# A change to a kernel

A Trainium2 kernel in raw Bass. Each change is traced through the code before it is run; then its result is given, and at the end why.

## The inputs

The reference program's inputs, by name, type and shape:

~~~text
L0_attn_x: float32 [8, 512, 128]
L0_attn_Wg: float32 [128, 128]
L0_attn_bg: float32 [128]
L0_attn_Wi: float32 [128, 128]
L0_attn_bi: float32 [128]
L0_attn_A: float32 [128]
L0_attn_Bp: float32 [128]
L0_attn_Cp: float32 [128]
L0_attn_Dp: float32 [128]
L0_attn_gamma: float32 [128]
L0_attn_beta: float32 [128]
L0_attn_Wfg: float32 [128, 128]
L0_attn_bfg: float32 [128]
L0_attn_Wfu: float32 [128, 128]
L0_attn_bfu: float32 [128]
L0_attn_Wfd: float32 [128, 128]
L0_attn_bfd: float32 [128]
L0_attn_Wo: float32 [128, 128]
L0_attn_bo: float32 [128]
L0_ffn_Wg: float32 [128, 12]
L0_ffn_Wup: float32 [12, 128, 512]
L0_ffn_bup: float32 [12, 512]
L0_ffn_Wdown: float32 [12, 512, 128]
L0_ffn_bdown: float32 [12, 128]
~~~

## The kernel

This version passes the check below. Parts that the changes do not touch are left out, as marked.

~~~python
from contextlib import ExitStack
import concourse.bass as bass
from concourse import mybir
F32 = mybir.dt.float32
BF16 = mybir.dt.bfloat16
F32R = mybir.dt.float32r
U32 = mybir.dt.uint32
I32 = mybir.dt.int32
ALU = mybir.AluOpType
ACT = mybir.ActivationFunctionType
AX = mybir.AxisListType
P = 128
D = 128
HID = 512
E = 12
K = 3
T = 4096
NH = 2
NT = T // P // NH
NQ = NT // 4
NTL = (K * NT * P + E * (P - 1)) // P
# ... lines 22 to 34 stand in the diff
class Queues:
    def __init__(self, sems):
        self.sem = sems
        self.q = {e: [] for e in sems}
        self.n = {e: 0 for e in sems}
        self.landed = {}
    def op(self, e, fn, *waits):
        self.n[e] += 1
        self.q[e].append((waits, fn, self.sem[e], 1))
        return self.sem[e], self.n[e]
    def dma(self, e, fn, sem, *waits):
        self.landed[sem.name] = self.landed.get(sem.name, 0) + 16
        self.q[e].append((waits, fn, sem, 16))
        return sem, self.landed[sem.name]
    def do(self, e, fn, *waits):
        self.q[e].append((waits, fn, None, 0))
    def wait(self, e, *waits):
        self.q[e].append((waits, None, None, 0))
    def emit(self, e, eng):
        seen = {}
        for waits, fn, sem, by in self.q[e]:
# ... lines 56 to 59 left out
            if fn is not None:
                i = fn(eng)
                if sem is not None:
                    i.then_inc(sem, by)
def macaron_kernel(nc, a, out):
    with ExitStack() as ctx:
        def sb(name, shape, dt=F32):
            return ctx.enter_context(nc.sbuf_tensor(name, shape, dt))
# ... lines 68 to 106 stand in the diff
            x.done = []
            chains.append(x)
        V = [sb(f"V{h}", [P, NT, 8]) for h in range(NH)]
# ... lines 110 to 171 stand in the diff
            t_v = dma("act", lambda e, n=n: e.dma_start(wat[n][:], a["attn_" + n]), s_v)
        t_v = dma("act", lambda e: e.dma_start(boB[:], a["attn_bo"].rearrange("(o d) -> o d", o=1).to_broadcast([P, D])), s_v)
        t = op("pool", lambda e: e.memset(ident[:], 0.0))
        t_id = op("pool", lambda e: e.affine_select(out=ident[:], in_=ident[:], compare_op=ALU.not_equal, fill=1.0,
                                                    base=0, pattern=[[-1, P]], channel_multiplier=1), t)
# ... lines 177 to 219 stand in the diff
        def bank():
            b = turn[0] % len(side_banks)
# ... lines 222 to 231 stand in the diff
                    i = e.bn_stats(c.st6[:, j, :], src[j])
                return i
            def aggr(e):
                for j in range(4):
# ... lines 236 to 239 left out
            t = op("dve", lambda e: e.tensor_scalar(c.v1[:], c.mv[:, :, 1], eps, None, ALU.add), t)
# ... lines 241 to 248 left out
            def scale(e):
# ... lines 250 to 253 left out
        def turn4(src, ready):
            b, ps, free = bank()
            def go(e):
                for j in range(4):
                    i = e.transpose(ps[:, j * P:(j + 1) * P], src[j], ident[:])
                return i
            return b, ps, op("pe", go, t_id, *ready, *free)
        def side_mm(w, rhs, ready):
            b, ps, free = bank()
# ... lines 263 to 269 stand in the diff
            tc = op("act", lambda e, ps=ps: e.activation(c.sT[:], ps[:], ACT.Copy), t)
            bank_free[b] = [tc]
            yield 0
            b, lg, free = bank()
            def logits(e):
                for j in range(4):
                    i = e.matmul(lg[:, j * E:(j + 1) * E], c.sT[:, j * P:(j + 1) * P], wgate[:], start=True, stop=True)
                return i
            t = op("pe", logits, tc, t_wg, *free)
            t = op("dve", lambda e: e.tensor_copy(c.L[:], lg[:, 0:4 * E].rearrange("p (t e) -> p t e", e=E)), t)
            bank_free[b] = [t]
            v = V[h][:, 4 * q:4 * q + 4, :]
            def maxes(e):
                for j in range(4):
                    i = e.max(v[:, j, :], c.L[:, j, :])
                return i
            def idxs(e):
# ... lines 287 to 304 stand in the diff
            b, ct, free = bank()
            def count(e):
                m = c.M[:, :, :].rearrange("p t e -> p (t e)")
                e.matmul(ct[:, 0:4 * E], LT[:], m, start=True, stop=True)
                for j in range(3):
                    e.matmul(ct[:, (j + 1) * E:4 * E].rearrange("p (t e) -> p t e", e=E), ones[:],
                             c.M[:, j:j + 1, :].to_broadcast([P, 3 - j, E]),
# ... lines 312 to 315 left out
            tp = op("pe", count, t, t_lt, *free)
            yield 0
            before = cap[:] if q == 0 else RC[h][:, (q - 1) % 2, :]
            t = op("dve", lambda e: e.tensor_tensor(
# ... lines 320 to 343 stand in the diff
        def route_tail(h):
            last = RC[h][:, (NQ - 1) % 2, :]
# ... lines 346 to 387 stand in the diff
                    skip_runtime_bounds_check_because=COUNTS)
                regs[("pad", h)] = v
# ... lines 390 to 401 stand in the diff
        def flat(x):
# ... lines 403 to 409 stand in the diff
            def size(g):
                return min(4, NTL - 4 * g)
            def registers(e, name, table, m, top):
                n, h, g = groups[m]
                def go(eng):
                    _, v = nc.values_load_multi_w_load_instructions(
                        table[h][0:1, 4 * g:4 * g + size(g)], engines=(eng.engine,), min_val=0, max_val=top,
                        skip_runtime_bounds_check_because=COUNTS)
                    for j in range(size(g)):
                        regs[(name, m, j)] = v[j]
                Q.do(e, go, t_tab[h])
            def load(m):
                n, h, g = groups[m]
                registers("sp", "row", eR, m, E * CAP - P)
                for j in range(size(g)):
                    t_x_in[m] = dma("sp", lambda e, j=j: e.dma_start(
                        xl[m % 2][:, j, :], xs[h][bass.ds(regs[("row", m, j)], P), :]),
                        s_xl[m % 2], *t_scat[h], t_pad[h], *xl_free[m % 2])
            def turn_x(m):
                n, h, g = groups[m]
# ... lines 430 to 448 stand in the diff
                hi, lo = xTh[m % 2][:, j * P:(j + 1) * P], xTl[m % 2][:, j * P:(j + 1) * P]
                def go(e):
                    r = regs[("w", m, j)]
# ... lines 452 to 472 stand in the diff
                m, h, k = tiles[i]
                g, j, b = k // 4, k % 4, i % NB
                n = size(g)
# ... lines 476 to 494 stand in the diff
            for i in range(len(tiles) + 4):
                if i < len(tiles):
                    m, h, k = tiles[i]
                    up(i)
                    if k % 4 == 0:
                        if m + 2 < len(groups):
                            load(m + 2)
                        if m + 1 < len(groups):
                            turn_x(m + 1)
                if 2 <= i < len(tiles) + 2:
                    turn_h(i - 2)
# ... lines 506 to 538 stand in the diff
            tx = op("act", lambda e, ps=ps: e.activation(c.sT[:], ps[:], ACT.Copy), t)
            bank_free[b] = [tx]
            yield 0
            def gated(wa, ba, bah, wb, bb, ready):
                b, ps, t = side_mm(wat[wa], c.sT, ready)
                tt = op("act", lambda e: e.activation(c.tg[:], ps[:], ACT.Tanh, bias=bah[:, 0:1], scale=0.5), t)
                ta = op("act", lambda e: e.activation(c.ag[:], ps[:], ACT.Identity, bias=vec[ba][:, 0:1]))
                bank_free[b] = [ta]
                b2, ps2, t2 = side_mm(wat[wb], c.sT, ready)
                yield 0
# ... lines 549 to 561 stand in the diff
            yield 4.5
            b, ps, t = turn4(xrq, [t])
            tx = op("act", lambda e, ps=ps: e.activation(c.sT[:], ps[:], ACT.Identity, bias=vec["beta"][:, 0:1],
                                                         scale=vec["gamma"][:, 0:1]), t)
            bank_free[b] = [tx]
# ... lines 567 to 573 stand in the diff
            b, po, free = bank()
            def outp(e):
                for j in range(4):
                    i = e.matmul(po[:, j * P:(j + 1) * P], c.sT[:, j * P:(j + 1) * P], wat["Wo"][:], start=True, stop=True)
                return i
# ... lines 579 to 585 stand in the diff
            bank_free[b] = [t]
            t = op("dve", lambda e: e.tensor_tensor(Xf, Xf, tmp, ALU.add), t)
            tokX[g] = [t]
# ... lines 589 to 595 stand in the diff
            yield from route_quad(c, h, q)
        class Steps:
            def __init__(self):
                self.now, self.vector, self.live = 0.0, 0.0, []
            def add(self, gen):
                self.live.append([self.now, gen])
            def tick(self):
                self.now += TILE
                for x in list(self.live):
                    if x[0] <= self.now:
                        work = next(x[1], None)
                        if work is None:
                            self.live.remove(x)
                        elif work:
                            self.vector = max(self.vector, self.now) + work * SLOW
                            x[0] = self.vector + LATE
                        else:
                            x[0] = self.now + TILE
        def side(h):
# ... lines 615 to 630 stand in the diff
        def first(h):
            st = Steps()
            q = 0
            while q < NQ or st.live:
                if q < NQ and len(st.live) < NC:
                    st.add(route_quad(chains[q % NC], h, q))
# ... lines 637 to 661 stand in the diff
        main = ffn(experts)
        for work in beside:
            for _ in range(NTL - AHEAD):
# ... lines 665 to 667 left out
            for _ in range(AHEAD):
# ... lines 669 to 671 left out
        Q.wait("sp", t_out[-1])
        block = ctx.enter_context(nc.Block())
        @block.sync
        def _(e):
            Q.emit("sp", e)
        @block.tensor
        def _(e):
            Q.emit("pe", e)
        @block.vector
        def _(e):
            Q.emit("dve", e)
        @block.scalar
        def _(e):
            Q.emit("act", e)
        @block.gpsimd
        def _(e):
# ... lines 688 to 707 left out
~~~

## The check

Each version is built for the chip and then run in the instruction-level simulator with its race detector on. The run must end, and the outputs must be finite and agree with the reference within bounds. A version can fail by a data race, a semaphore race, a deadlock, NaN or inf, wrong values, a read of memory that it has not written, or a refusal by the build. The simulator fills memory that was never written with NaN and refuses most reads of bytes that still belong to an earlier tile. The race detector takes semaphore waits and drains, with what follows from them, as order. Queue order serves between TensorE's matmuls and transposes, except in the row-tile case below; on another engine it does not order a compute instruction's write after an earlier compute instruction's read, whatever the distance. It also counts as data races, when nothing orders them, two engines on one PSUM bank and 32-partition quadrant, reads included; two matmuls from different row tiles of one tiling mode into one bank and quadrant; and two Pool instructions in which different Q7 cores both read or both write the same 16 partitions, the cores being counted from each operand's start partition. A wait on an engine's compute instruction covers its earlier compute instructions. Most reads of SBUF or PSUM bytes last written under another tensor's name are refused, padding included.

## Change 1, to the kernel above

~~~diff
--- before.py
+++ after.py
@@ -22,13 +22,15 @@
 NG = (NTL + 3) // 4
 CAP = NT * P + P
 NC = 3
-NYG = 12
+DX = D + 4
+OUTSIDE = 1.0e5
 NB = 3
-START = 6
-STRIDE = 6
-TILE = 2.3
-SLOW = 1.2
-LATE = 1.0
+NGB = 2
+START = 4
+STRIDE = 4
+TILE = 2.2
+SLOW = 0.8
+LATE = 0.4
 AHEAD = 8
 LAG = 5
 RSQRT_SEED = float(0x5F3759DF)
@@ -68,39 +70,40 @@
         def sem(name):
             return ctx.enter_context(nc.semaphore(name))
         psum = [ctx.enter_context(nc.psum_tensor(f"ps{i}", [P, 512], F32)) for i in range(8)]
-        xs = [nc.dram_tensor(f"xs{h}", [E * CAP, D], F32, kind="Internal").ap() for h in range(NH)]
-        ys = [nc.dram_tensor(f"ys{h}", [NTL * P, D], F32, kind="Internal").ap() for h in range(NH)]
+        xs = [nc.dram_tensor(f"xs{h}", [E * CAP, DX], F32, kind="Internal").ap() for h in range(NH)]
+        yk = [nc.dram_tensor(f"yk{h}", [K * NT * P, D], F32, kind="Internal").ap() for h in range(NH)]
         WH, WL = sb("WH", [P, E, HID], F32R), sb("WL", [P, E, HID], F32R)
-        WD = sb("WD", [P, E, HID])
-        B3, D3 = sb("B3", [3, E, HID], BF16), sb("D3", [3, E, D], BF16)
-        one3 = sb("one3", [3, P], BF16)
+        DH, DL = sb("DH", [P, E, HID], F32R), sb("DL", [P, E, HID], F32R)
+        B3 = sb("B3", [3 * E, HID + D], BF16)
+        sel = sb("sel", [3 * E, E, P], BF16)
         X = sb("X", [P, NH * NT, D])
-        XN = [sb(f"XN{h}", [P, NT, D]) for h in range(NH)]
+        XN = [sb(f"XN{h}", [P, NT, DX]) for h in range(NH)]
         wgate = sb("wgate", [P, E])
         wat = {n: sb("w_" + n, [P, D]) for n in ("Wg", "Wi", "Wfg", "Wfu", "Wfd", "Wo")}
         vec = {n: sb("v_" + n, [P, 1]) for n in
                ("bg", "bi", "A", "Bp", "Cp", "Dp", "gamma", "beta", "bfg", "bfu", "bfd")}
         bgh, bfgh, cB, cD, bc = (sb(n, [P, 1]) for n in ("bgh", "bfgh", "cB", "cD", "bc"))
         boB = sb("boB", [P, D])
-        Arep = sb("Arep", [P, 512])
         ident = sb("ident", [P, P])
         LT = sb("LT", [P, P], BF16)
         ones = sb("ones", [P, P], BF16)
         io12i, io12 = sb("io12i", [P, E], I32), sb("io12", [P, E])
         capi, cap = sb("capi", [P, E], I32), sb("cap", [P, E])
         ioci, ioc = sb("ioci", [P, NT], I32), sb("ioc", [P, NT])
-        iotli, iotl = sb("iotli", [1, NTL], I32), sb("iotl", [1, NTL])
+        iotli, iotl = sb("iotli", [P, NTL], I32), sb("iotl", [P, NTL])
+        toki = sb("toki", [P, NT], I32)
         one12 = sb("one12", [P, E])
-        zero = sb("zero", [P, D])
+        pad = sb("pad", [P, DX])
         class Chain:
             pass
         chains = []
         for c in range(NC):
             x = Chain()
-            x.sT, x.tg, x.ag, x.u2 = (sb(f"{n}{c}", [P, 512]) for n in ("sT", "tg", "ag", "u2"))
+            x.sT, x.tg, x.ag = (sb(f"{n}{c}", [P, 512]) for n in ("sT", "tg", "ag"))
             x.st6, x.mv = sb(f"st6{c}", [P, 4, 6]), sb(f"mv{c}", [P, 4, 2])
             x.v1, x.nr, x.na, x.nb = (sb(f"{n}{c}", [P, 4]) for n in ("v1", "nr", "na", "nb"))
-            x.L, x.IX, x.IF = sb(f"L{c}", [P, 4, E]), sb(f"IX{c}", [P, 4, 8], U32), sb(f"IF{c}", [P, 4, K])
+            x.L, x.IX = sb(f"L{c}", [P, 4, E]), sb(f"IX{c}", [P, 4, 8], U32)
+            x.OH = sb(f"OH{c}", [P, K, 4, E], BF16)
             x.M01, x.M = sb(f"M01{c}", [P, 4, E]), sb(f"M{c}", [P, 4, E], BF16)
             x.SL2, x.tk = sb(f"SL2{c}", [P, 4, E]), sb(f"tk{c}", [P, K, 4, E])
             x.SLF = sb(f"SLF{c}", [P, K, 4])
@@ -110,62 +113,63 @@
         dV, eV = sb("dV", [P, NT, K]), sb("eV", [P, NT, K])
         sV, rV = sb("sV", [P, NT]), sb("rV", [P, NT])
         WK = [sb(f"WK{h}", [P, NT, K]) for h in range(NH)]
-        OH = [sb(f"OH{h}", [P, K, NT, E], BF16) for h in range(NH)]
         SX = [sb(f"SX{h}", [P, K, NT], U32) for h in range(NH)]
-        SXF = [sb(f"SXF{h}", [P, K, NT]) for h in range(NH)]
-        SY = [sb(f"SY{h}", [P, K, NT], U32) for h in range(NH)]
         RC = [sb(f"RC{h}", [P, 2, E]) for h in range(NH)]
         cnt, nte, end, base, dlt, enl = (sb(n, [P, E]) for n in ("cnt", "nte", "end", "base", "dlt", "enl"))
-        gt = sb("gt", [P, E, NT])
-        tky, SYF = sb("tky", [P, K, NT, E]), sb("SYF", [P, K, NT])
-        ie, EF, RF = (sb(n, [1, NTL]) for n in ("ie", "EF", "RF"))
-        ge, oe = sb("ge", [1, NTL, E]), sb("oe", [1, NTL, E])
+        ie, RF = sb("ie", [P, NTL]), sb("RF", [1, NTL])
+        EF = [sb(f"EF{h}", [P, NTL]) for h in range(NH)]
+        PEN = [sb(f"PEN{h}", [P, NTL]) for h in range(NH)]
         eW = [sb(f"eW{h}", [1, NTL], U32) for h in range(NH)]
         eD = [sb(f"eD{h}", [1, NTL], U32) for h in range(NH)]
         eR = [sb(f"eR{h}", [1, NTL], U32) for h in range(NH)]
         eP = [sb(f"eP{h}", [1, E], U32) for h in range(NH)]
-        xl = [sb(f"xl{i}", [P, 4, D]) for i in range(2)]
+        xl = [sb(f"xl{i}", [P, 4, DX]) for i in range(2)]
         xTh = [sb(f"xTh{i}", [P, 512], F32R) for i in range(2)]
         xTl = [sb(f"xTl{i}", [P, 512], F32R) for i in range(2)]
-        G = [sb(f"G{i}", [P, 512]) for i in range(NB)]
-        hT = [sb(f"hT{i}", [P, 512]) for i in range(NB)]
+        G = [sb(f"G{i}", [P, 512]) for i in range(NGB)]
+        hTh = [sb(f"hTh{i}", [P, 512], F32R) for i in range(NB)]
+        hTl = [sb(f"hTl{i}", [P, 512], F32R) for i in range(NB)]
         Ys = [sb(f"Ys{i}", [P, 4, D]) for i in range(2)]
-        YG = sb("YG", [P, NYG, D])
+        eq, dk, dr = sb("eq", [P, 4, 2]), sb("dk", [P, 4]), sb("dr", [P, 4])
+        row = [sb(f"row{i}", [P, 4], U32) for i in range(4)]
+        YG = sb("YG", [P, K, 4 * D])
+        yf = YG[:, :, :].rearrange("p k n -> p (k n)")
+        ge = yf[:, 0:NTL * E].rearrange("p (i e) -> p i e", e=E)
+        gt = yf[:, NTL * E:NTL * E + E * NT].rearrange("p (e t) -> p e t", t=NT)
         s_eng = {e: sem("s_" + e) for e in ("pe", "dve", "act", "pool")}
         Q = Queues({**s_eng, "sp": s_eng["pe"]})
         op, dma = Q.op, Q.dma
         s_x = [sem(f"s_x{i}") for i in range(NH * NQ)]
         s_w, s_wg, s_v, s_br, s_b3 = (sem(n) for n in ("s_w", "s_wg", "s_v", "s_br", "s_b3"))
-        s_up = [sem(f"s_up{i}") for i in range(6)]
+        s_up, s_dn = [sem(f"s_up{i}") for i in range(4)], [sem(f"s_dn{i}") for i in range(4)]
         s_pad = [sem(f"s_pad{h}") for h in range(NH)]
         s_xl = [sem(f"s_xl{i}") for i in range(2)]
-        s_ys = [sem(f"s_ys{i}") for i in range(2)]
+        s_yk = [sem(f"s_yk{i}") for i in range(8)]
         s_sc = [sem(f"s_sc{h}") for h in range(NH)]
-        s_yg = [sem(f"s_yg{i}") for i in range(NYG)]
+        s_yg = [sem(f"s_yg{i}") for i in range(12)]
         s_out = sem("s_out")
         xv = a["x"].rearrange("b s d -> (b s) d").rearrange("(t p) d -> p t d", p=P)
         ov = out.rearrange("b s d -> (b s) d").rearrange("(t p) d -> p t d", p=P)
         t_x = {}
-        for q in range(NH * NQ):
-            t_x[q] = dma("sp", lambda e, q=q: e.dma_start(X[:, 4 * q:4 * q + 4, :], xv[:, 4 * q:4 * q + 4, :]), s_x[q])
+        def load_x(q):
+            t_x[q] = dma("sp", lambda e: e.dma_start(X[:, 4 * q:4 * q + 4, :], xv[:, 4 * q:4 * q + 4, :]), s_x[q])
+        for q in range(NQ):
+            load_x(q)
             if q == 0:
                 t_wg = dma("sp", lambda e: e.dma_start(wgate[:], a["ffn_Wg"]), s_wg)
-        stage = [G[0], G[1], G[2], hT[0], hT[1], hT[2]]
-        yf = YG[:, :, :].rearrange("p s d -> p (s d)")
         br = [yf[0:E, 0:HID + D], yf[0:E, HID + D:2 * (HID + D)], yf[0:E, 0:HID + D]]
-        bp = [x[0:E, :].bitcast(BF16)[:, 0:HID + D] for x in (chains[2].tg, chains[2].ag, chains[2].u2)]
+        bp = [x[0:E, :].bitcast(BF16)[:, 0:HID + D] for x in (chains[1].tg, chains[1].ag, chains[2].tg)]
         t_br = dma("sp", lambda e: e.dma_start(br[0][:, 0:HID], a["ffn_bup"]), s_br)
         t_br = dma("sp", lambda e: e.dma_start(br[0][:, HID:HID + D], a["ffn_bdown"]), s_br)
-        t_up, stage_free = {}, {}
-        def load_up(x):
-            t_up[x] = dma("sp", lambda e: e.dma_start(stage[x % 6][:], a["ffn_Wup"][x]), s_up[x % 6],
-                          *stage_free.get(x - 6, []))
-        for x in range(6):
-            load_up(x)
+        t_up, t_dn = {}, {}
         for x in range(E):
-            t_w = dma("sp", lambda e, x=x: e.dma_start(
-                WD[:, x, :].rearrange("p (c d) -> p c d", d=D),
-                a["ffn_Wdown"][x].rearrange("(c p) d -> p c d", p=P)), s_w)
+            t_up[x // 3] = dma("sp", lambda e, x=x: e.dma_start(WL[:, x, :].bitcast(F32), a["ffn_Wup"][x]), s_up[x // 3])
+        for x in range(E):
+            t_dn[x // 3] = dma("sp", lambda e, x=x: e.dma_start(
+                DL[:, x, :].bitcast(F32).rearrange("p (c d) -> p c d", d=D),
+                a["ffn_Wdown"][x].rearrange("(c p) d -> p c d", p=P)), s_dn[x // 3])
+        for q in range(NQ, NH * NQ):
+            load_x(q)
         for n in vec:
             t_v = dma("act", lambda e, n=n: e.dma_start(vec[n][:], a["attn_" + n].rearrange("(p o) -> p o", o=1)), s_v)
         for n in wat:
@@ -177,43 +181,49 @@
         op("pool", lambda e: e.iota(io12i[:], [[1, E]], base=0, channel_multiplier=0))
         op("pool", lambda e: e.iota(capi[:], [[CAP, E]], base=0, channel_multiplier=0))
         op("pool", lambda e: e.iota(ioci[:], [[P, NT]], base=0, channel_multiplier=0))
-        ti = op("pool", lambda e: e.iota(iotli[:], [[1, NTL]], base=0, channel_multiplier=0))
+        op("pool", lambda e: e.iota(iotli[:], [[1, NTL]], base=0, channel_multiplier=0))
+        ti = op("pool", lambda e: e.iota(toki[:], [[P, NT]], base=0, channel_multiplier=1))
         t = op("pool", lambda e: e.memset(LT[:], 1.0))
         t = op("pool", lambda e: e.affine_select(out=LT[:], in_=LT[:], compare_op=ALU.is_gt, fill=0.0,
                                                  base=0, pattern=[[1, P]], channel_multiplier=-1), t)
-        op("pool", lambda e: e.memset(one3[:], 1.0))
+        t = op("pool", lambda e: e.memset(sel[:], 0.0))
+        for n in range(3):
+            t = op("pool", lambda e, n=n: e.affine_select(
+                out=sel[:], in_=sel[:], compare_op=ALU.not_equal, fill=1.0, base=-E * n, pattern=[[-1, E], [0, P]],
+                channel_multiplier=1), t)
         t_lt = op("pool", lambda e: e.memset(ones[:], 1.0))
         op("dve", lambda e: e.memset(one12[:], 1.0))
-        t_zero = op("dve", lambda e: e.memset(zero[:], 0.0))
+        t = op("dve", lambda e: e.memset(pad[:], 0.0))
+        t_padrow = op("dve", lambda e: e.memset(pad[:, DX - 1:DX], OUTSIDE), t)
+        for h in range(NH):
+            op("dve", lambda e, h=h: e.tensor_copy(XN[h][:, :, DX - 1], toki[:]), ti)
         op("dve", lambda e: e.tensor_copy(io12[:], io12i[:]), ti)
         op("dve", lambda e: e.tensor_copy(cap[:], capi[:]))
         op("dve", lambda e: e.tensor_copy(ioc[:], ioci[:]))
         t_cst = op("dve", lambda e: e.tensor_copy(iotl[:], iotli[:]))
         def split_weights():
-            for x in range(E):
-                t = op("act", lambda e, x=x: e.activation(WH[:, x, :], stage[x % 6][:], ACT.Copy), t_up[x])
-                t = op("dve", lambda e, x=x: e.tensor_tensor(WL[:, x, :], stage[x % 6][:], WH[:, x, :].bitcast(F32),
-                                                             ALU.subtract), t, t_up[x])
-                stage_free[x] = [t]
-                if x + 6 < E:
-                    load_up(x + 6)
-            t_split = t
+            for hi, lo, there in ((WH, WL, t_up), (DH, DL, t_dn)):
+                for g in range(4):
+                    h3, l3 = hi[:, 3 * g:3 * g + 3, :], lo[:, 3 * g:3 * g + 3, :]
+                    t = op("act", lambda e, h3=h3, l3=l3: e.activation(h3, l3.bitcast(F32), ACT.Copy), there[g])
+                    t = op("dve", lambda e, h3=h3, l3=l3: e.tensor_tensor(l3, l3.bitcast(F32), h3.bitcast(F32),
+                                                                          ALU.subtract), t)
+            return t
+        def split_biases():
+            t = None
             for n in range(3):
-                t = op("dve", lambda e, n=n: e.tensor_copy(bp[n], br[n]), t_br, t)
+                t = op("dve", lambda e, n=n: e.tensor_copy(bp[n], br[n]), t_br, *([t] if t else []))
+                t_b3 = dma("sp", lambda e, n=n: e.dma_start(B3[n * E:n * E + E, :], bp[n]), s_b3, t)
                 if n < 2:
-                    t2 = op("dve", lambda e, n=n: e.tensor_tensor(br[n + 1], br[n], bp[n], ALU.subtract), t)
-                dma("sp", lambda e, n=n: e.dma_start(B3[n:n + 1, :, :], bp[n][:, 0:HID]), s_b3, t)
-                t_b3 = dma("sp", lambda e, n=n: e.dma_start(D3[n:n + 1, :, :], bp[n][:, HID:HID + D]), s_b3, t)
-                t = t2
-            return t_split, t_b3
+                    t = op("dve", lambda e, n=n: e.tensor_tensor(br[n + 1], br[n], bp[n], ALU.subtract), t)
+            yg_free[0] = yg_free[1] = yg_free[2] = [t]
+            return t_b3
         def attn_consts():
             op("dve", lambda e: e.tensor_scalar(bgh[:], vec["bg"][:], 0.5, None, ALU.mult), t_v)
             op("dve", lambda e: e.tensor_scalar(bfgh[:], vec["bfg"][:], 0.5, None, ALU.mult))
             op("dve", lambda e: e.tensor_scalar(cD[:], vec["Dp"][:], 0.5, None, ALU.mult))
             t = op("dve", lambda e: e.tensor_tensor(bc[:], vec["Bp"][:], vec["Cp"][:], ALU.mult))
-            op("dve", lambda e: e.tensor_scalar(cB[:], bc[:], 0.5, None, ALU.mult), t)
-            t = op("dve", lambda e: e.memset(Arep[:], 0.0))
-            return op("dve", lambda e: e.tensor_scalar(Arep[:], Arep[:], vec["A"][:, 0:1], None, ALU.add), t)
+            return op("dve", lambda e: e.tensor_scalar(cB[:], bc[:], 0.5, None, ALU.mult), t)
         side_banks = psum[5:8]
         bank_free = [[] for _ in side_banks]
         turn = [0]
@@ -222,10 +232,11 @@
             turn[0] += 1
             return b, side_banks[b], bank_free[b]
         tokX = {g: [t_x[g]] for g in range(NH * NQ)}
-        tokSX, tokSY = [[], []], [[], []]
+        tokWK = [[], []]
         tokRC, t_tab, t_scat, t_load = [[], []], [None, None], [[], []], [[], []]
         t_ys, t_gat = [[], []], [[], []]
         t_pad = [None, None]
+        yg_free = [[] for _ in range(4 * K)]
         def norm_rows(c, src, dst, eps, ready, dst_free=()):
             def stats(e):
                 for j in range(4):
@@ -263,7 +274,7 @@
             return b, ps, op("pe", lambda e: e.matmul(ps[:], w[:], rhs[:], start=True, stop=True), *ready, *free)
         def route_quad(c, h, q):
             g = h * NQ + q
-            dst = [XN[h][:, 4 * q + j, :] for j in range(4)]
+            dst = [XN[h][:, 4 * q + j, 0:D] for j in range(4)]
             t_xn = norm_rows(c, [X[:, 4 * g + j, :] for j in range(4)], dst, 1e-5, tokX[g] + c.done, t_scat[h])
             yield 4.5
             b, ps, t = turn4(dst, [t_xn])
@@ -287,18 +298,19 @@
                 for j in range(4):
                     i = e.max_index(c.IX[:, j, :], v[:, j, :], c.L[:, j, :])
                 return i
-            t = op("dve", maxes, t, *tokSY[h])
+            t = op("dve", maxes, t, *tokWK[h])
             t = op("dve", idxs, t)
-            t = op("dve", lambda e: e.tensor_copy(c.IF[:], c.IX[:, :, 0:K]), t)
+            who = XN[h][:, 4 * q:4 * q + 4, D:D + K]
+            t = t_who = op("dve", lambda e: e.tensor_copy(who, c.IX[:, :, 0:K]), t)
             yield 1.5
-            oh = [OH[h][:, k, 4 * q:4 * q + 4, :] for k in range(K)]
+            oh = [c.OH[:, k, :, :] for k in range(K)]
             def hot(e):
                 for k in range(K):
-                    i = e.tensor_tensor(oh[k], c.IF[:, :, k:k + 1].to_broadcast([P, 4, E]),
+                    i = e.tensor_tensor(oh[k], who[:, :, k:k + 1].to_broadcast([P, 4, E]),
                                         io12[:, :].rearrange("p (o e) -> p o e", o=1).to_broadcast([P, 4, E]),
                                         ALU.is_equal)
                 return i
-            t = op("dve", hot, t, t_cst, *tokSY[h])
+            t = op("dve", hot, t, t_cst, *tokWK[h])
             t = op("dve", lambda e: e.tensor_tensor(c.M01[:], oh[0], oh[1], ALU.add), t)
             t = op("dve", lambda e: e.tensor_tensor(c.M[:], c.M01[:], oh[2], ALU.add), t)
             yield 1.0
@@ -320,24 +332,23 @@
                 c.SL2[:], ct[:, 0:4 * E].rearrange("p (t e) -> p t e", e=E),
                 before.rearrange("p (o e) -> p o e", o=1).to_broadcast([P, 4, E]), ALU.add), tp, *tokRC[h])
             tokRC[h] = [op("dve", lambda e: e.tensor_tensor(RC[h][:, q % 2, :], ct[:, 4 * E:5 * E], before, ALU.add),
-                           *tokRC[h], *tokSY[h])]
+                           *tokRC[h], *tokWK[h])]
             bank_free[b] = list(tokRC[h])
             t = op("dve", lambda e: e.tensor_tensor(
                 c.tk[:, :, :, :].rearrange("p k t e -> p k (t e)"),
-                OH[h][:, :, 4 * q:4 * q + 4, :].rearrange("p k t e -> p k (t e)"),
+                c.OH[:, :, :, :].rearrange("p k t e -> p k (t e)"),
                 c.SL2[:, :, :].rearrange("p t e -> p (t e)").rearrange("p (o n) -> p o n", o=1).to_broadcast([P, K, 4 * E]),
                 ALU.mult), t)
-            t = op("dve", lambda e: e.tensor_reduce(SXF[h][:, :, 4 * q:4 * q + 4], c.tk[:], AX.X, ALU.add), t, *tokSY[h])
-            t = op("dve", lambda e: e.tensor_copy(SX[h][:, :, 4 * q:4 * q + 4], SXF[h][:, :, 4 * q:4 * q + 4]), t,
+            t = op("dve", lambda e: e.tensor_reduce(c.SLF[:], c.tk[:], AX.X, ALU.add), t, *tokWK[h])
+            t = op("dve", lambda e: e.tensor_copy(SX[h][:, :, 4 * q:4 * q + 4], c.SLF[:]), t,
                    *t_scat[h])
-            tokSX[h] = [t]
             c.done = [t]
             for j in range(4):
                 for k in range(K):
                     x = dma("pool", lambda e, j=j, k=k: e.indirect_dma_start(
                         xs[h], bass.IndirectOffsetOnAxis(SX[h][:, k, 4 * q + j:4 * q + j + 1], 0),
                         XN[h][:, 4 * q + j, :], None, bounds_check=E * CAP - 1, oob_is_err=False),
-                        s_sc[h], t, t_xn, *t_load[h])
+                        s_sc[h], t, t_xn, t_who, *t_load[h])
             if q == NQ - 1:
                 t_scat[h] = [x]
             yield 1.5
@@ -346,42 +357,40 @@
             t = op("dve", lambda e: e.tensor_tensor(cnt[:], last, cap[:], ALU.subtract), *tokRC[h])
             op("dve", lambda e: e.tensor_copy(eP[h][:], last[0:1, :]))
             t = op("dve", lambda e: e.tensor_tensor(
-                gt[:], cnt[:, :].rearrange("p (e o) -> p e o", o=1).to_broadcast([P, E, NT]),
-                ioc[:, :].rearrange("p (o t) -> p o t", o=1).to_broadcast([P, E, NT]), ALU.is_gt), t)
-            t = op("dve", lambda e: e.tensor_reduce(nte[:], gt[:], AX.X, ALU.add), t)
+                gt, cnt[:, :].rearrange("p (e o) -> p e o", o=1).to_broadcast([P, E, NT]),
+                ioc[:, :].rearrange("p (o t) -> p o t", o=1).to_broadcast([P, E, NT]), ALU.is_gt), t, *yg_free[0], *yg_free[1])
+            t = op("dve", lambda e: e.tensor_reduce(nte[:], gt, AX.X, ALU.add), t)
             t = op("dve", lambda e: e.tensor_tensor_scan(end[:], one12[:], nte[:], 0.0, ALU.mult, ALU.add), t)
             op("dve", lambda e: e.tensor_scalar(enl[:], end[:], -1.0, None, ALU.add), t)
             t = op("dve", lambda e: e.tensor_tensor(base[:], end[:], nte[:], ALU.subtract), t)
             td = op("dve", lambda e: e.scalar_tensor_tensor(dlt[:], base[:], float(P), cap[:], ALU.mult, ALU.subtract), t)
-            t = op("dve", lambda e: e.tensor_scalar(ie[:], iotl[:], enl[0:1, E - 1:E], None, ALU.min), td)
+            t = op("dve", lambda e: e.tensor_scalar(ie[:], iotl[:], enl[:, E - 1:E], None, ALU.min), td)
+            op("dve", lambda e: e.tensor_scalar(PEN[h][:], iotl[:], enl[:, E - 1:E], OUTSIDE, ALU.is_gt, ALU.mult))
             t = op("dve", lambda e: e.tensor_tensor(
-                ge[:], ie[:, :].rearrange("p (i o) -> p i o", o=1).to_broadcast([1, NTL, E]),
-                end[0:1, :].rearrange("p (o e) -> p o e", o=1).to_broadcast([1, NTL, E]), ALU.is_ge), t)
-            t = op("dve", lambda e: e.tensor_reduce(EF[:], ge[:], AX.X, ALU.add), t)
-            op("dve", lambda e: e.tensor_scalar(eW[h][:], EF[:], float(HID), None, ALU.mult), t)
-            op("dve", lambda e: e.tensor_scalar(eD[h][:], EF[:], float(D), None, ALU.mult))
+                ge, ie[:, :].rearrange("p (i o) -> p i o", o=1).to_broadcast([P, NTL, E]),
+                end[:, :].rearrange("p (o e) -> p o e", o=1).to_broadcast([P, NTL, E]), ALU.is_ge), t)
+            t = op("dve", lambda e: e.tensor_reduce(EF[h][:], ge, AX.X, ALU.add), t)
+            op("dve", lambda e: e.tensor_scalar(eW[h][:], EF[h][0:1, :], float(HID), None, ALU.mult), t)
+            op("dve", lambda e: e.tensor_scalar(eD[h][:], EF[h][0:1, :], float(D), None, ALU.mult))
             t = op("dve", lambda e: e.tensor_tensor(
-                oe[:], EF[:, :].rearrange("p (i o) -> p i o", o=1).to_broadcast([1, NTL, E]),
+                ge[0:1], EF[h][0:1, :].rearrange("p (i o) -> p i o", o=1).to_broadcast([1, NTL, E]),
                 io12[0:1, :].rearrange("p (o e) -> p o e", o=1).to_broadcast([1, NTL, E]), ALU.is_equal), t)
             t = op("dve", lambda e: e.tensor_tensor(
-                ge[:], oe[:], dlt[0:1, :].rearrange("p (o e) -> p o e", o=1).to_broadcast([1, NTL, E]), ALU.mult), t)
-            t = op("dve", lambda e: e.tensor_reduce(RF[:], ge[:], AX.X, ALU.add), t)
-            t_tab[h] = op("dve", lambda e: e.scalar_tensor_tensor(eR[h][:], ie[:], float(P), RF[:], ALU.mult, ALU.subtract), t)
+                ge[0:1], ge[0:1], dlt[0:1, :].rearrange("p (o e) -> p o e", o=1).to_broadcast([1, NTL, E]), ALU.mult), t)
+            t = op("dve", lambda e: e.tensor_reduce(RF[:], ge[0:1], AX.X, ALU.add), t)
+            yg_free[0] = yg_free[1] = [t]
+            t_tab[h] = op("dve", lambda e: e.scalar_tensor_tensor(eR[h][:], ie[0:1, :], float(P), RF[:], ALU.mult,
+                                                                  ALU.subtract), t)
             yield 7
-            t = op("dve", lambda e: e.tensor_tensor(
-                tky[:, :, :, :].rearrange("p k t e -> p (k t) e"), OH[h][:, :, :, :].rearrange("p k t e -> p (k t) e"),
-                dlt[:, :].rearrange("p (o e) -> p o e", o=1).to_broadcast([P, K * NT, E]), ALU.mult), td)
             t2 = op("dve", lambda e: e.tensor_tensor(
                 dV[:], V[h][:, :, 0:K], V[h][:, :, 0:1].to_broadcast([P, NT, K]), ALU.subtract))
             t2 = op("act", lambda e: e.activation(eV[:], dV[:], ACT.Exp), t2)
             yield 1.5
             t2 = op("dve", lambda e: e.tensor_reduce(sV[:], eV[:], AX.X, ALU.add), t2)
             t2 = op("dve", lambda e: e.reciprocal(rV[:], sV[:]), t2)
-            op("dve", lambda e: e.scalar_tensor_tensor(
+            tokWK[h] = [op("dve", lambda e: e.scalar_tensor_tensor(
                 WK[h][:], eV[:], 0.5, rV[:, :].rearrange("p (t o) -> p t o", o=1).to_broadcast([P, NT, K]),
-                ALU.mult, ALU.mult), t2)
-            t = op("dve", lambda e: e.tensor_reduce(SYF[:], tky[:], AX.X, ALU.add), t)
-            tokSY[h] = [op("dve", lambda e: e.tensor_tensor(SY[h][:], SYF[:], SXF[h][:], ALU.add), t, *t_gat[h])]
+                ALU.mult, ALU.mult), t2)]
             def pads(e):
                 _, v = nc.values_load_multi_w_load_instructions(
                     eP[h][0:1, :], engines=(e.engine,), min_val=0, max_val=E * CAP - P,
@@ -390,12 +399,14 @@
             Q.do("sp", pads, t_tab[h])
             for x in range(E):
                 t_pad[h] = dma("sp", lambda e, x=x: e.dma_start(
-                    xs[h][bass.ds(regs[("pad", h)][x], P), :], zero[:]), s_pad[h], t_zero, *t_load[h])
+                    xs[h][bass.ds(regs[("pad", h)][x], P), :], pad[:]), s_pad[h], t_padrow, *t_load[h])
             yield 1.5
         COUNTS = "worked out on the chip from counts of at most a half's tokens"
         regs = {}
-        xl_free, xT_free, H_free, Ys_free = ([[], []] for _ in range(4))
-        G_free, hT_free = ([[] for _ in range(NB)] for _ in range(2))
+        xl_free, xT_free, H_free = ([[], []] for _ in range(3))
+        Ys_free = [[] for _ in range(8)]
+        t_row = {}
+        G_free, hT_free = [[] for _ in range(NGB)], [[] for _ in range(NB)]
         XT_free, HT_free, Y_free = [], [], []
         xT_ready = [None, None]
         t_G, t_hT = {}, {}
@@ -403,7 +414,7 @@
             return x[:, :, :].rearrange("p e n -> p (e n)")
         def ffn(halves):
             HB, HTB, XTB, YB = psum[0:2], psum[2], psum[3], psum[4]
-            UH, UL, DN, UB, DB = (flat(x) for x in (WH, WL, WD, B3, D3))
+            UH, UL, VH, VL, SEL = (flat(x) for x in (WH, WL, DH, DL, sel))
             t_x_in = {}
             groups = [(n, h, g) for n, h in enumerate(halves) for g in range(NG)]
             tiles = [(m, h, 4 * g + j) for m, (n, h, g) in enumerate(groups) for j in range(min(4, NTL - 4 * g))]
@@ -430,19 +441,31 @@
                 w = size(g) * P
                 def go(e):
                     for j in range(size(g)):
-                        i = e.transpose(XTB[:, j * P:(j + 1) * P], xl[m % 2][:, j, :], ident[:])
+                        i = e.transpose(XTB[:, j * P:(j + 1) * P], xl[m % 2][:, j, 0:D], ident[:])
                     return i
                 t = op("pe", go, t_x_in[m], *XT_free)
                 xl_free[m % 2] = [t]
                 if g == NG - 1:
                     t_load[h] = [t]
+                k = size(g)
+                t_r = op("dve", lambda e: e.tensor_tensor(
+                    eq[:, 0:k, :], xl[m % 2][:, 0:k, D + 1:D + K],
+                    EF[h][:, 4 * g:4 * g + k].rearrange("p (j o) -> p j o", o=1).to_broadcast([P, k, 2]),
+                    ALU.is_equal), t_x_in[m], t_tab[h])
+                t_r = op("dve", lambda e: e.scalar_tensor_tensor(dk[:, 0:k], eq[:, 0:k, 1], 2.0, eq[:, 0:k, 0],
+                                                                 ALU.mult, ALU.add), t_r)
+                t_r = op("dve", lambda e: e.scalar_tensor_tensor(
+                    dr[:, 0:k], dk[:, 0:k], float(NT * P), xl[m % 2][:, 0:k, DX - 1], ALU.mult, ALU.add), t_r)
+                t_row[m] = op("dve", lambda e: e.tensor_tensor(row[m % 4][:, 0:k], dr[:, 0:k], PEN[h][:, 4 * g:4 * g + k],
+                                                               ALU.add), t_r, *sum(Ys_free[4 * (m % 2):4 * (m % 2) + 4], []))
+                xl_free[m % 2].append(t_r)
                 t = op("act", lambda e: e.activation(xTh[m % 2][:, 0:w], XTB[:, 0:w], ACT.Copy), t, *xT_free[m % 2])
                 t = op("dve", lambda e: e.tensor_tensor(
                     xTl[m % 2][:, 0:w], XTB[:, 0:w], xTh[m % 2][:, 0:w].bitcast(F32), ALU.subtract), t)
                 XT_free[:] = [t]
                 xT_ready[m % 2] = t
                 registers("pe", "w", eW, m, HID * (E - 1))
-                registers("pe", "d", eD, m, D * (E - 1))
+                registers("pe", "d", eD, m, P * (E - 1))
             def up(i):
                 m, h, k = tiles[i]
                 j, b = k % 4, i % 2
@@ -452,21 +475,22 @@
                     e.matmul(HB[b][:], hi, UH[:, bass.ds(r, HID)], start=True, stop=False)
                     e.matmul(HB[b][:], hi, UL[:, bass.ds(r, HID)], start=False, stop=False)
                     e.matmul(HB[b][:], lo, UH[:, bass.ds(r, HID)], start=False, stop=False)
-                    return e.matmul(HB[b][:], one3[:], UB[:, bass.ds(r, HID)], start=False, stop=True)
-                t = op("pe", go, xT_ready[m % 2], t_w, t_split, t_b3, t_lt, *H_free[b])
+                    return e.matmul(HB[b][:], SEL[:, bass.ds(regs[("d", m, j)], P)], B3[:, 0:HID], start=False, stop=True)
+                t = op("pe", go, xT_ready[m % 2], t_split, t_b3[0], t_lt, *H_free[b])
                 xT_free[m % 2] = [t]
-                t = op("act", lambda e: e.activation(G[i % NB][:], HB[b][:], ACT.Gelu), t, *G_free[i % NB])
+                t = op("act", lambda e: e.activation(G[i % NGB][:], HB[b][:], ACT.Gelu), t, *G_free[i % NGB])
                 H_free[b] = [t]
                 t_G[i] = t
             def turn_h(i):
                 b = i % NB
                 def go(e):
                     for c in range(4):
-                        x = e.transpose(HTB[:, c * P:(c + 1) * P], G[b][:, c * P:(c + 1) * P], ident[:])
+                        x = e.transpose(HTB[:, c * P:(c + 1) * P], G[i % NGB][:, c * P:(c + 1) * P], ident[:])
                     return x
                 t = op("pe", go, t_G[i], *HT_free)
-                G_free[b] = [t]
-                t = op("act", lambda e: e.activation(hT[b][:], HTB[:], ACT.Copy), t, *hT_free[b])
+                G_free[i % NGB] = [t]
+                t = op("act", lambda e: e.activation(hTh[b][:], HTB[:], ACT.Copy), t, *hT_free[b])
+                t = op("dve", lambda e: e.tensor_tensor(hTl[b][:], HTB[:], hTh[b][:].bitcast(F32), ALU.subtract), t)
                 HT_free[:] = [t]
                 t_hT[i] = t
             def down(i):
@@ -476,19 +500,21 @@
                 def go(e):
                     r = regs[("w", m, j)]
                     for c in range(4):
-                        e.matmul(YB[:, 0:P], hT[b][:, c * P:(c + 1) * P], DN[:, bass.ds(r + c * P, P)],
-                                 start=(c == 0), stop=False)
-                    return e.matmul(YB[:, 0:P], one3[:], DB[:, bass.ds(regs[("d", m, j)], D)], start=False, stop=True)
+                        hi, lo, at = hTh[b][:, c * P:(c + 1) * P], hTl[b][:, c * P:(c + 1) * P], bass.ds(r + c * P, P)
+                        e.matmul(YB[:, 0:P], hi, VH[:, at], start=(c == 0), stop=False)
+                        e.matmul(YB[:, 0:P], hi, VL[:, at], start=False, stop=False)
+                        e.matmul(YB[:, 0:P], lo, VH[:, at], start=False, stop=False)
+                    return e.matmul(YB[:, 0:P], SEL[:, bass.ds(regs[("d", m, j)], P)], B3[:, HID:HID + D], start=False, stop=True)
                 t = op("pe", go, t_hT[i], *Y_free)
                 hT_free[b] = [t]
-                t = op("act", lambda e: e.activation(Ys[m % 2][:, j, :], YB[:, 0:P], ACT.Copy), t, *Ys_free[m % 2])
+                y = 4 * (m % 2) + j
+                t = op("act", lambda e: e.activation(Ys[m % 2][:, j, :], YB[:, 0:P], ACT.Copy), t, *Ys_free[y])
                 Y_free[:] = [t]
-                if j == n - 1:
-                    ysv = ys[h].rearrange("(t p) d -> p t d", p=P)
-                    Ys_free[m % 2] = [dma("act", lambda e: e.dma_start(
-                        ysv[:, 4 * g:4 * g + n, :], Ys[m % 2][:, 0:n, :]), s_ys[m % 2], t, *t_gat[h])]
-                    if g == NG - 1:
-                        t_ys[h] = Ys_free[0] + Ys_free[1]
+                Ys_free[y] = [dma("pool", lambda e: e.indirect_dma_start(
+                    yk[h], bass.IndirectOffsetOnAxis(row[m % 4][:, j:j + 1], 0), Ys[m % 2][:, j, :], None,
+                    bounds_check=K * NT * P - 1, oob_is_err=False), s_yk[y], t, t_row[m], *t_gat[h])]
+                if k == NTL - 1:
+                    t_ys[h] = sum(Ys_free, [])
             load(0)
             turn_x(0)
             load(1)
@@ -506,33 +532,34 @@
                 if i >= 4:
                     down(i - 4)
                 yield
-        yg_free = [[] for _ in range(NYG)]
+        bufs = [YG[:, k, :] for k in range(K)]
+        bufs += [x[:, :, :].rearrange("p t n -> p (t n)")[:, k * 512:k * 512 + 512] for x in XN for k in range(K)]
+        bufs += [x[:] for x in (chains[0].sT, chains[0].tg, chains[0].ag)]
+        bufs = [x.rearrange("p (t d) -> p t d", t=4) for x in bufs]
         t_in = {}
-        def gather(h, q):
-            for k in range(K):
-                for j in range(4):
-                    s = (12 * q + 4 * k + j) % NYG
-                    t_in[(q, k, j)] = dma("pool", lambda e, k=k, j=j, s=s: e.indirect_dma_start(
-                        YG[:, s, :], None, ys[h], bass.IndirectOffsetOnAxis(SY[h][:, k, 4 * q + j:4 * q + j + 1], 0),
-                        bounds_check=NTL * P - 1, oob_is_err=False), s_yg[s], *t_ys[h], *tokSY[h], *yg_free[s])
-            t_gat[h] = [t_in[(q, k, j)] for k in range(K) for j in range(4)]
-        def combine(h, q):
+        def load_y(h, q, s, k):
+            b = K * s + k
+            src = yk[h].rearrange("(k t p) d -> k p t d", k=K, p=P)[k]
+            t_in[(h, q, k)] = b, dma("sp", lambda e: e.dma_start(bufs[b], src[:, 4 * q:4 * q + 4, :]),
+                                     s_yg[b], *t_ys[h], *yg_free[b])
+            t_gat[h] = [t_in[(h, x, y)][1] for x in range(q + 1) for y in range(K) if (h, x, y) in t_in]
+        def combine(h, q, reload):
             g = h * NQ + q
             ts = tokX[g]
             for k in range(K):
+                b, t = t_in[(h, q, k)]
                 now = []
                 for j in range(4):
-                    s = (12 * q + 4 * k + j) % NYG
-                    x = op("dve", lambda e, k=k, j=j, s=s: e.scalar_tensor_tensor(
-                        X[:, 4 * g + j, :], YG[:, s, :], WK[h][:, 4 * q + j, k:k + 1], X[:, 4 * g + j, :],
-                        ALU.mult, ALU.add), t_in[(q, k, j)], *(ts if k == 0 else [ts[j]]))
-                    yg_free[s] = [x]
-                    now.append(x)
-                ts = now
+                    now.append(op("dve", lambda e, k=k, j=j, b=b: e.scalar_tensor_tensor(
+                        X[:, 4 * g + j, :], bufs[b][:, j, :], WK[h][:, 4 * q + j, k:k + 1], X[:, 4 * g + j, :],
+                        ALU.mult, ALU.add), t, *tokWK[h], *(ts if k == 0 else [ts[j]])))
+                ts = yg_free[b] = now
+                if reload and q + 1 < NQ:
+                    load_y(h, q + 1, 0, k)
             tokX[g] = ts
         def attn(c, g):
             h, q = g // NQ, g % NQ
-            xrq = [XN[h][:, 4 * q + j, :] for j in range(4)]
+            xrq = [XN[h][:, 4 * q + j, 0:D] for j in range(4)]
             t = norm_rows(c, [X[:, 4 * g + j, :] for j in range(4)], xrq, 1e-5, tokX[g] + c.done, t_scat[h])
             yield 4.5
             b, ps, t = turn4(xrq, [t])
@@ -549,13 +576,14 @@
                 t = op("dve", lambda e: e.scalar_tensor_tensor(c.ag[:], ps2[:], vec[bb][:, 0:1], c.ag[:], ALU.add,
                                                                ALU.mult), t2, ta)
                 bank_free[b2] = [t]
-                return op("dve", lambda e: e.scalar_tensor_tensor(c.u2[:], c.tg[:], 1.0, c.ag[:], ALU.add, ALU.mult), t, tt)
+                return op("dve", lambda e: e.scalar_tensor_tensor(c.tg[:], c.tg[:], 1.0, c.ag[:], ALU.add, ALU.mult), t, tt)
             tu = yield from gated("Wg", "bg", bgh, "Wi", "bi", [tx, t_v, t_acst])
-            tw = op("act", lambda e: e.activation(c.ag[:], c.u2[:], ACT.Copy, scale=cD[:, 0:1]), tu)
-            t = op("dve", lambda e: e.tensor_tensor_scan(c.tg[:], Arep[:], c.u2[:], 0.0, ALU.mult, ALU.add), tu)
-            t = op("dve", lambda e: e.scalar_tensor_tensor(c.tg[:], c.tg[:], cB[:, 0:1], c.ag[:], ALU.mult, ALU.add), t, tw)
+            tw = op("act", lambda e: e.activation(c.ag[:], c.tg[:], ACT.Copy, scale=cD[:, 0:1]), tu)
+            t = op("dve", lambda e: e.tensor_tensor_scan(c.sT[:], vec["A"][:, 0:1].to_broadcast([P, 512]), c.tg[:], 0.0,
+                                                               ALU.mult, ALU.add), tu)
+            t = op("dve", lambda e: e.scalar_tensor_tensor(c.sT[:], c.sT[:], cB[:, 0:1], c.ag[:], ALU.mult, ALU.add), t, tw)
             yield 3.0
-            b, ps, t = turn4([c.tg[:, j * P:(j + 1) * P] for j in range(4)], [t])
+            b, ps, t = turn4([c.sT[:, j * P:(j + 1) * P] for j in range(4)], [t])
             yield 0
             t = norm_rows(c, [ps[:, j * P:(j + 1) * P] for j in range(4)], xrq, 1e-3, [t])
             bank_free[b] = [t]
@@ -567,7 +595,7 @@
             yield 0
             tu = yield from gated("Wfg", "bfg", bfgh, "Wfu", "bfu", [tx])
             yield 1.4
-            b, ps, t = side_mm(wat["Wfd"], c.u2, [tu])
+            b, ps, t = side_mm(wat["Wfd"], c.tg, [tu])
             to = op("act", lambda e, ps=ps: e.activation(c.sT[:], ps[:], ACT.Identity, bias=vec["bfd"][:, 0:1], scale=0.5), t)
             bank_free[b] = [to]
             yield 0
@@ -579,7 +607,7 @@
             t = op("pe", outp, to, *free)
             yield 0
             Xf = X[:, 4 * g:4 * g + 4, :]
-            tmp = c.tg[:, :].rearrange("p (t d) -> p t d", d=D)
+            tmp = c.ag[:, :].rearrange("p (t d) -> p t d", d=D)
             t = op("dve", lambda e: e.tensor_tensor(
                 tmp, po[:, :].rearrange("p (t d) -> p t d", d=D),
                 boB[:, :].rearrange("p (o d) -> p o d", o=1).to_broadcast([P, 4, D]), ALU.add), t)
@@ -589,7 +617,7 @@
             c.done = [t]
         def chain(h, q):
             c = chains[q % NC]
-            combine(h, q)
+            combine(h, q, True)
             yield 3.3
             yield from attn(c, h * NQ + q)
             yield 1.0
@@ -615,16 +643,17 @@
             for _ in range(LAG):
                 yield
             st = Steps()
-            gather(h, 0)
+            for k in range(K):
+                load_y(h, 0, 0, k)
             n = q = 0
+            started = []
             while q < NQ or st.live:
                 n += 1
-                if q < NQ and n >= START + STRIDE * q and (q < NC or len(st.live) < NC):
-                    st.add(chain(h, q))
+                if q < NQ and n >= START + STRIDE * q and (q < NC or started[q - NC] not in [x[1] for x in st.live]):
+                    started.append(chain(h, q))
+                    st.add(started[q])
                     q += 1
                 st.tick()
-                if q < NQ and n == START + STRIDE * (q - 1):
-                    gather(h, q)
                 yield
             for _ in route_tail(h):
                 yield
@@ -637,25 +666,31 @@
                     q += 1
                 st.tick()
                 yield
+            if h == 0:
+                t_b3.append(split_biases())
             for _ in route_tail(h):
                 yield
         def final(h):
             for _ in range(LAG):
                 yield
             for q in range(NQ):
-                gather(h, q)
-                for _ in range(START):
-                    yield
-                combine(h, q)
+                for k in range(K):
+                    yg_free[K * q + k] = yg_free[K * q + k] + t_scat[0] + t_scat[1] + chains[0].done
+                    load_y(h, q, q, k)
+            for _ in range(START):
+                yield
+            for q in range(NQ):
+                combine(h, q, False)
+                yield
                 g = h * NQ + q
                 t_out.append(dma("sp", lambda e, g=g: e.dma_start(ov[:, 4 * g:4 * g + 4, :], X[:, 4 * g:4 * g + 4, :]),
                                  s_out, *tokX[g]))
         def run(gen):
             for _ in gen:
                 pass
-        t_out = []
+        t_out, t_b3 = [], []
         run(first(0))
-        t_split, t_b3 = split_weights()
+        t_split = split_weights()
         t_acst = attn_consts()
         experts = [0, 1, 0, 1]
         beside = [first(1), side(0), side(1), final(0)]
~~~

### Trace

1. Hunks in order.
- Constants: `DX = 132`, `NGB = 2`, new pacing; NT = 16, NQ = 4, NTL = (6144+1524)//128 = 59, NG = 15.
- Buffers: `xs`, `XN`, `xl`, `pad` widen to DX; `yk` replaces `ys`; `DH`, `DL` (F32R) replace `WD`; `B3` [36,640], `sel` [36,12,128]; `Arep`, `u2`, `OH[h]`, `SY`, `tky` go; `hTh`, `hTl`, `row`, `EF[h]`, `PEN[h]` come; `ge`, `gt` are views of `YG`.
- Loads: weights go by `"sp"` DMA into `WL`/`DL` viewed as F32 and are split in place; `split_biases` is separate.
- Pool and DVE constants: `toki`, `sel`, `pad`, column 131 of `XN`.
- `route_quad`, `route_tail`: `who` columns, `tokWK`, `yg_free[0..1]`.
- `ffn`: `row` computed in `turn_x`; `down` scatters into `yk` on `s_yk[0..7]`.
- `load_y`, `combine`, `attn`, `side`, `first`, `final`: twelve `bufs`, changed chain pacing.

2. Does SBUF hold it? Bytes per partition: WH, WL, DH, DL 98304; B3 1280; sel 3072; X 16384; XN 16896; wat 3072; boB, ident, LT, ones 1536; pad 528; small constants about 1000. Each chain is 6144+192+192+128+288+192+96+192+576+48 = 8048, so three take 24144. Bytes: V 1024; dV to enl about 1800; ie to eP about 2900; xl 4224; xT 8192; G 4096; hTh, hTl 12288; Ys 4096; YG 6144; eq to row 128. The total is about 211,000 bytes. The Trainium skill page "SBUF — State Buffer" gives 224 KiB active, about 208 KiB = 212,992 after the descriptor scratch. The margin is near 2,000 bytes before the alignment padding of the small tensors. This fits on the printed sizes, narrowly.

3. Are the weight loads legal? A float32r destination would count as a cast, but `WL[:, x, :].bitcast(F32)` makes both sides F32, so these are plain copies on SP. `s_up[g]` gets three DMAs and `t_up[g]` holds the full 48. ACT writes `h3` after `there[g]`; DVE rewrites `l3` in place after ACT's token. `split_weights` returns the last DVE token, which covers all eight, and `up` waits `t_split`. Every matmul that reads DH or DL follows an `up` on PE.

4. Is `sel` right? The memset is followed by three `affine_select`s chained through `t`, filling 1.0 where p − 12n − e = 0. `SEL[:, ds(128·e, 128)]` then picks rows e, 12+e, 24+e of `B3`, which sums the three bf16 pieces. Both operands have 36 partitions from 0. `t_lt` is issued later on Pool and covers `sel`. The chain of waits orders the Pool instructions on `sel`.

5. Are all 132 columns of `XN` written before the scatter? The norm writes 0:128, `who` writes 128:131, and the `toki` copy writes 131. That copy is an earlier DVE instruction, covered by `t`. `pad` is fully memset, and its column 131 is 1e5, so pad rows fail `bounds_check` and are dropped.

6. `split_biases` aliases. `bp` is chains[1].tg, chains[1].ag, chains[2].tg; the SP DMAs read them onto `s_b3`, total 48. `attn` writes these later. A chain in `side(0)` starts from `combine`, which waits `load_y`, which waits `t_ys[0]`, the scatters behind `down` and `up`, and `up` waited `t_b3[0]`. `br` occupies `yf` 0:1280; `ge` is 0:708 and `gt` 708:900. The first `gt` write waits `yg_free[0]`, set to the last subtract. The n = 2 copy, issued after that subtract, reads `br[2]` = `yf[0:12, 0:640]`. `gt` at 708:900 misses it.

7. The `ge` write at 0:708 does overlap that n = 2 read, a write after an earlier read on DVE. It waits `t`, the `ie` instruction, which is issued after the copy. A wait on an engine's compute instruction covers its earlier compute instructions, so the order holds. `yg_free[2]` = the last subtract also guards the load into 1024:1536, last read by that subtract.

8. `route_tail(h)` against `load_y` into `YG`. After `side(0)`'s last `combine`, `yg_free[0]` and `yg_free[1]` hold its DVE tokens, and the `gt` write waits for both. The tail then resets them to the `RF` reduce, and the next `load_y` waits for that. `PEN[h]` reads `enl` unwaited itself, but `ie` just before waited `td`, later than `enl`. Rewrites of `EF[h]` and `PEN[h]` wait a DVE token of the tail, later than all `turn_x` reads of the earlier pass in issue order. The interleave lines 665 to 671 are left out.

9. `turn_x` scratch. The `eq` write for group m waits `t_x_in[m]` and `t_tab[h]` only. The earlier reader is the `dk` instruction of m−1. `load(m)` was issued at the tile step of m−2, before `turn_x(m-1)`, so its `xl_free` holds tokens of `turn_x(m-2)`. That does not cover m−1. What else has DVE waited on in between? `dr` of m−1 waits `t_r`, the `dk` instruction itself, and `t_row[m-1]` waits `dr`. DVE has therefore seen `dk` complete before it issues `eq` of m, and the order follows from that wait. `dk` of m waits `eq` of m, later than `dr` of m−1. `dr` of m waits `dk` of m, later than `t_row[m-1]`. All three close.

10. `row[m % 4]` reuse. `turn_x(m)` is issued at i = 4(m−1) (first pass), when `down` has covered tiles up to i−5, the last of group m−3; `down(i-4)`, the first tile of m−2, follows in the same step. So `Ys_free[4*(m%2):]` holds the scatters of m−4, exactly the readers of `row[m%4]`. At a pass edge (last size 59−56 = 3), group 15 starts at tile 59 and `turn_x(16)` runs with downs up to tile 54. Slots 0..3 then hold group 12 (tiles 48 to 51), and 12 % 4 = 0, as needed. `turn_x(15)` at i = 56 sees group 11 in slots 4..7. `turn_x(17)` at i = 63 has downs up to 58, and slots 4..7 hold group 13. Correct.

11. `yk` completeness. Each token appears once per k; `dk` is 0, 1 or 2 from the expert match; `row` = dk·2048 + token. Repeated tiles past `enl` get `PEN` 1e5 and are skipped. All 6144 rows are written once. `t_ys[h]` collects eight slots at k = 58. Each `s_yk[y]` has one DMA in flight, because the `Ys` write waits `Ys_free[y]`. The second pass waits `t_gat[h]`.

12. `final(0)` loads `bufs` 0 to 11: `YG`, `XN[0]` 0:1536, `XN[1]`, and chains[0]. The waits add `t_scat[0]`, `t_scat[1]` and `chains[0].done`. `side(1)` has routed fully by then; its last DVE token follows ACT and PE use of the chain. `t_scat[1]` is the full count of `s_sc[1]`. `final(1)` waits the `combine` tokens. In `side` only `bufs` 0 to 2 are used, reloaded per k after `yg_free[b] = now`.

13. `attn`. The scan writes `c.sT` after `tu`; `tu` follows `t2`, the later matmul reading `c.sT`. `tmp` in `c.ag` follows `outp`, which follows `to` and `tu`. The scan takes a step-0 broadcast of `vec["A"]` as a tensor input; step-0 inputs are ordinary access patterns, both starting at partition 0. `c.OH` reuse is ordered through `c.done` at the norm.

14. No certain fault was found. The riskiest new access is the `eq` rewrite in `turn_x`, closed by the `dr` instruction's wait on `t_r`. The next risk is the thin SBUF margin, which would show as a refusal by the build. The forecast is a pass.

Verdict before the run: it passes the check (chance of passing: 57 in 100).

### Result

The version failed with a data race.

~~~text
RaceCondition: Single-core race (core 0)
WRITE(G0) without proper synchronization with prior op READ(G0) which is PE instruction #85, but this WRITE is only synchronized with PE instructions through #84.
Prior Instruction I-2630 :  PE Matmult out=[dt.float32@ps2_set:[[512, 128], [1, 128]]] in=[dt.float32@ident_set:[[128, 128], [1, 128]], dt.float32@G0_set:[[512, 128], [1, 128]]] start_tensor_calc=True stop_tensor_calc=True is_transpose=True tile_size=(128, 128) tile_position=(0, 0) 
Current Instruction I-22487 : ACT Activation wait:S[s_pe]>=17 out=[dt.float32@G0_set:[[512, 128], [1, 512]]] in=[dt.float32@ps0_set:[[512, 128], [1, 512]], 0, 1, 0] func=ActivationFunctionType.Gelu  update:S[s_act]++1
~~~

## Trying a fix

The message concerns `G0`: the ACT Gelu I-22487 writes it while its wait, `s_pe` >= 17, covers PE only through #84; PE #85, the transpose I-2630 into `ps2`, reads it. The counts fit tile 2. Twelve PE ops from four routed quads, `turn_x(0)`, `up(0)`, `turn_x(1)` and `up(1)` make 16, so 17 is `up(2)` itself, and `turn_h(0)` comes directly behind. `NGB = 2` makes tile 2 reuse tile 0's `G`, but the loop calls `up(i)` before `turn_h(i - 2)`. `G_free[0]` is therefore still empty at `up(2)`; later tiles get a token two tiles too old. With three buffers that order was enough. The transpose must be issued, and its token stored, before `up(i)`. Reordering the two calls keeps two buffers; a third costs 2048 bytes, which the thin margin does not hold. The other rotated buffers have their releases recorded before reuse.

~~~diff
--- before.py
+++ after.py
@@ -520,4 +520,6 @@
             load(1)
             for i in range(len(tiles) + 4):
+                if 2 <= i < len(tiles) + 2:
+                    turn_h(i - 2)
                 if i < len(tiles):
                     m, h, k = tiles[i]
@@ -528,6 +530,4 @@
                         if m + 1 < len(groups):
                             turn_x(m + 1)
-                if 2 <= i < len(tiles) + 2:
-                    turn_h(i - 2)
                 if i >= 4:
                     down(i - 4)
~~~

Each Gelu from tile 2 on now waits the transposes of tile i-2, the last readers of its buffer. No cycle arises: those transposes wait a Gelu queued two steps earlier, and the `hTh` copy waits `down(i-5)`, issued a step before. `down` keeps its place, so the `row` and `Ys` reuse is unchanged, and no space is added. The remaining risk is a second fault in the later passes, in the `yk` scatters or the aliased `bufs`, hidden behind this early race. Chance of passing: 72 in 100.

The patched version passed the check.

The patched version passed, so the race on `G0` is gone and no later fault showed in the check; it was not run on a chip. The patch cures the fault and keeps both `G` buffers. It gives up issuing `up(i)` ahead of `turn_h(i - 2)` on PE and ACT. "later tiles get a token two tiles too old" holds from tile 4; `up(3)` found `G_free[1]` empty. The count of 16 assumes no side work in left-out lines 665 to 671.

## Why change 1 failed

The rule is that a token list protects a slot only if the slot's last reader has stored its token, or a token that covers it is stored, before the next writer looks the list up. It comes from the code, where `*G_free[...]` is evaluated when `up(i)` is called, and from the Trainium skill, "Trainium Architecture — The Big Picture": engines are ordered only through semaphores.

In the kernel before the change, `NB = 3` made tile i−3 the slot's last user, and its `turn_h` had been issued one trip earlier.

A chip would be harmed, since the Gelu of tile i can overwrite tile i−2's activations before or while TensorE reads them.

The trace in hindsight. Step 1 lists "`NGB = 2`" and step 2 counts "G 4096", but no step visited the reuse of `G`. Steps 9 and 10 followed the `ffn` loop for the `turn_x` scratch (`eq`, `dk`, `dr`) and `row` only, and left unchecked whether `G_free` still worked after the ring shrank from 3 slots to 2. The printed loop shows `up(i)` above `turn_h(i - 2)`, and running its first three trips by hand exposes the early lookup.

Step 14's "No certain fault was found" and its choice of the `eq` rewrite as riskiest follow from that gap. Steps 6 and 7 name the wrong token: `split_biases` stores `yg_free[0]`, `yg_free[1]` and `yg_free[2]` after its loop, when `t` is the n = 2 copy and not the last subtract. That copy comes after the subtract, so the guards they describe still hold. Step 2's conclusion held: the build accepted the layout, and the patched version added no space. Step 10's reuse of `row` rests on where `down` is issued, which the patch left in place.

To carry over. When a change lowers the slot count of a ring buffer in a software-pipelined loop, run the first trips by hand up to the first reuse of a slot. Check that the reader which sets the slot's free token is issued before the writer that looks the token up.
